# Four-layer linear-attention transformer with layer norms and a ternary feed-forward ending

A Trainium2 kernel in raw Bass, and a series of changes to it. Each change is traced through the code, then its result is given.

The kernel runs eight steps, one per layer and batch, and in each step after the first it also finishes the feed-forward half that the step before left for the other batch. A batch is handled as two pairs of 1024 columns. PE multiplies into a ring of four PSUM tiles, Scalar evaluates the table functions, Vector does the norms and splits, and Pool computes low parts. Values that need more precision are held as a high part `xh` and a low part `xl`, and both are multiplied. Counting semaphores order the engines: most producers raise a count once per pair or part, and most consumers wait for a number computed from the step and the pair.

## The inputs

The reference program's inputs, by name, type and shape:

~~~text
L0_attn_x: float32 [2, 2048, 128]
L0_attn_Wq: float32 [4, 128, 128]
L0_attn_bq: float32 [4, 128]
L0_attn_Wk: float32 [4, 128, 128]
L0_attn_bk: float32 [4, 128]
L0_attn_Wv: float32 [4, 128, 128]
L0_attn_bv: float32 [4, 128]
L0_attn_Wo: float32 [4, 128, 128]
L0_attn_bo: float32 [4, 128]
L0_attn_ln1_s: float32 [4, 128]
L0_attn_ln1_b: float32 [4, 128]
L0_attn_W1: float32 [4, 128, 512]
L0_attn_b1: float32 [4, 512]
L0_attn_W2: float32 [4, 512, 128]
L0_attn_b2: float32 [4, 128]
L0_attn_ln2_s: float32 [4, 128]
L0_attn_ln2_b: float32 [4, 128]
L0_ffn_W_fc: float32 [512, 128]
L0_ffn_ln_w: float32 [512]
L0_ffn_ln_b: float32 [512]
L0_ffn_W_proj: float32 [128, 512]
~~~

## The kernel

This version passes the check below. Parts that the changes do not touch are left out, as marked.

~~~python
from contextlib import ExitStack
import concourse.bass as bass
from concourse import mybir
P = 128
LAYERS = 4
BATCHES = 2
SEQ = 2048
TOKENS = BATCHES * SEQ
BANK = 512
PAIR = 2 * BANK
PAIRS = TOKENS // PAIR
PAIRS_PER_BATCH = PAIRS // BATCHES
FF = 512
FT = FF // P
ROW = 128
ROWS_PER_PAIR = PAIR // ROW
ROWS = PAIRS_PER_BATCH * ROWS_PER_PAIR
STEPS = LAYERS * BATCHES
LOW = 32
ZEPS = 1e-6
BLOCK_EPS = 1e-6
OUTER_EPS = 1e-5
# ... lines 23 to 25 left out
ALU = mybir.AluOpType
ACT = mybir.ActivationFunctionType
AX = mybir.AxisListType
WQ, WK, WV, WO, W1, W2 = 0, P, 2 * P, 3 * P, 4 * P, 4 * P + FF
PAR = W2 + FF
BQ, BK, BV, BO, LN1S, LN1B = range(6)
B2, LN2S, LN2B = range(3)
NATT, NOUT = 6, 3
LAYER_COLS = PAR + NATT + NOUT + FT
QKV = 3 * P
RSQRT_STEPS = 9
FOLD_STEPS = 7
RING = 4
ORDER = [("k", 0), ("v", 0), ("q", 0), ("k", 1), ("v", 1), ("q", 1), ("f", 0), ("fold", 0), ("o", 0), ("o", 1),
# ... lines 40 to 43 left out
OF_STEP_BEFORE = ("f", "c2", "v2", "r2")
HIDDEN = [[("h", p, j) for j in range(FT)] for p in range(PAIRS)]
TURNS = [("f2", 2), ("f2+", 2), ("cx", 0), ("cx", 1), ("f2", 3), ("f2+", 3), ("vx", 0), ("c2", 2), ("c2", 3),
# ... lines 47 to 51 left out
LAST = [key for key in TURNS if key[0][-1] != "+"]
def build(nc, x_in, layers_in, fc_in, proj_in, ffn_ln_in, out):
    with ExitStack() as ctx:
        def sb(name, shape, dt=F32):
            return ctx.enter_context(nc.sbuf_tensor(name, shape, dt))
        def sem(name):
            return ctx.enter_context(nc.semaphore(name))
# ... lines 59 to 108 left out
        tile = [ctx.enter_context(nc.psum_tensor(f"tile{n}", [P, PAIR], F32)) for n in range(RING)]
# ... lines 110 to 131 left out
        squares_of = {"1": sq1, "2": sq2, "x": sq1, "z": sq2}
        def cols(n, p):
            return slice(n * SEQ + p * PAIR, n * SEQ + (p + 1) * PAIR)
        def bank_cols(n, p, at, width):
            return slice(n * SEQ + p * PAIR + at, n * SEQ + p * PAIR + at + width)
        def ge(eng, sem, value):
            if not isinstance(value, int) or value > 0:
                eng.wait_ge(sem, value)
        def slot_of(key):
            return ORDER.index(key) % RING
        def last_slot_of(key):
            return LAST.index(key) % RING
        def reader(t, key):
            kind, p = key[0], key[1]
            of_t = 2 * t + p + 1
            of_b = 2 * (t - 1) + p + 1
            return {
                "k": (k_ready, of_t), "v": (kv_ready, of_t), "q": (q_max, of_t), "o": (o_once, of_t),
                "fold": (bias_ready, t + 1), "h": (h_ready, 2 * FT * t + p * FT + key[-1] + 1),
                "c1": (yc_ready["1"], of_t), "v1": (rsqrt["1"], (of_t - 1) * RSQRT_STEPS + 1),
                "r1": (x_norm["1"], 3 * t + 2 + p), "f": (f_ready, of_b), "c2": (yc_ready["2"], of_b),
                "v2": (rsqrt["2"], (t - 1) * RSQRT_STEPS + 1), "r2": (x_norm["2"], of_b),
            }[kind]
        def last_reader(key):
            kind, p = key[0], key[1]
            if kind == "h":
                return h_ready, 2 * FT * STEPS + p * FT + key[-1] + 1
            if kind[0] in "cvr" and kind[1] in "2xz":
                k = kind[1]
                first = 2 * STEPS - PAIRS if k == "2" else 0
                calls = STEPS - 1 if k == "2" else p
                return {"c": (yc_ready[k], first + p + 1), "v": (rsqrt[k], calls * RSQRT_STEPS + 1),
                        "r": (x_norm[k], first + p + 1)}[kind[0]]
            return {"f2": (f_ready, 2 * STEPS - PAIRS + p + 1), "f": (p_out, p + 1), "rf": (y_step, p + 1),
                    "g": (moment, 3 * p + 2)}[kind]
        block = ctx.enter_context(nc.Block())
        @block.sync
        def _(sp):
            def load_x(p):
                sp.dma_start(x[:, p * PAIR:(p + 1) * PAIR], x_in[:, p * PAIR:(p + 1) * PAIR]).then_inc(x_loaded[p], 16)
# ... lines 172 to 184 left out
            for n in range(BATCHES):
                sp.wait_ge(c_mm["2"], 2 * (STEPS - BATCHES + n) + 2)
                sp.dma_start(y[:, n * SEQ:(n + 1) * SEQ], x_in[:, n * SEQ:(n + 1) * SEQ]).then_inc(x_again[n], 16)
            for p in range(PAIRS):
                sp.wait_ge(x_norm["z"], p + 1)
                sp.dma_start(out[:, p * PAIR:(p + 1) * PAIR], x[:, p * PAIR:(p + 1) * PAIR]).then_inc(stored, 16)
            sp.wait_ge(stored, 16 * PAIRS)
        @block.gpsimd
        def _(pool):
# ... lines 194 to 199 left out
            pool.memset(rr3[:, :].bitcast(F32), 0.0).then_inc(const_ready, 1)
            pool.memset(ones[:, :], 1.0).then_inc(const_ready, 1)
            pool.memset(ones_ff[:, :], 1.0 / FF).then_inc(const_ready, 1)
            pool.wait_ge(zero_ready, 4)
            pool.affine_select(out=center[:, :], in_=center[:, :], compare_op=ALU.not_equal, fill=1.0 - 1.0 / P,
                               base=0, pattern=[[-1, P]], channel_multiplier=1).then_inc(const_ready, 1)
            pool.memset(slide[:, ROWS - 1:ROWS], 1.0 / P).then_inc(const_ready, 1)
            pool.memset(slide_ff[:, ROWS - 1:ROWS], 1.0 / FF).then_inc(const_ready, 1)
            pool.affine_select(out=pick[:, :, :], in_=pick[:, :, :], compare_op=ALU.not_equal, fill=1.0,
                               base=0, pattern=[[-1, ROWS], [0, P]], channel_multiplier=1).then_inc(zero_ready, 1)
            pool.wait_ge(zero_ready, 5)
            pool.affine_select(out=pick[:, :, :], in_=pick[:, :, :], compare_op=ALU.not_equal, fill=1.0,
                               base=-LOW, pattern=[[-1, ROWS], [0, P]], channel_multiplier=1).then_inc(const_ready, 1)
            for p in range(PAIRS_PER_BATCH, PAIRS):
                c = cols(p // 2, p % 2)
                pool.wait_ge(x_loaded[p], 16)
                pool.wait_ge(x_hi["2"], p)
                pool.tensor_copy(xh[:, c], x[:, c]).then_inc(x_hi["2"], 1)
                pool.wait_ge(x_hi["2"], p + 1)
                pool.wait_ge(x_lo["2"], p)
                pool.tensor_tensor(xl[:, c], x[:, c], xh[:, c].bitcast(F32), ALU.subtract).then_inc(x_lo["2"], 1)
            def low_sums(n, done):
                for p in range(PAIRS_PER_BATCH):
                    c = cols(n, p)
                    pool.wait_ge(y_hi["2"], done + p + 1)
                    pool.tensor_tensor(xl[:, c], y[:, c], xh[:, c].bitcast(F32), ALU.subtract).then_inc(y_lo["2"], 1)
            def low_parts(n, t):
                low_sums(n, 2 * (t - 1))
                for p in range(PAIRS_PER_BATCH):
                    pool.wait_ge(x_new["2"], 2 * (t - 1) + p + 1)
                    pool.tensor_tensor(xl[:, cols(n, p)], x[:, cols(n, p)], xh[:, cols(n, p)].bitcast(F32),
                                       ALU.subtract).then_inc(x_lo["2"], 1)
            with pool.Fori(0, LAYERS - 1) as i:
                low_parts(0, 2 * i + 1)
                low_parts(1, 2 * i + 2)
            low_sums(0, 2 * (STEPS - 2))
            low_sums(1, 2 * (STEPS - 1))
            for p in range(PAIRS):
                pool.wait_ge(h_ready, 2 * FT * STEPS + p * FT + 2)
                if p >= 2:
                    pool.wait_ge(g_mm, 2 * (p - 1))
                pool.tensor_tensor(kw[:, p % 2, :], h[:, p % 2, 0:PAIR], h[:, p % 2, PAIR:2 * PAIR],
                                   ALU.add).then_inc(g_part, 1)
                for j in range(2, FT):
                    pool.wait_ge(h_ready, 2 * FT * STEPS + p * FT + j + 1)
                    pool.wait_ge(g_part, p * (FT - 1) + j - 1)
                    pool.tensor_tensor(kw[:, p % 2, :], kw[:, p % 2, :], h[:, p % 2, j * PAIR:(j + 1) * PAIR],
                                       ALU.add).then_inc(g_part, 1)
        @block.scalar
        def _(act):
            def squares(k, slot, n, p, done, reuse=None):
                act.wait_ge(c_mm[k], done + 1)
                if reuse is not None:
                    act.wait_ge(var_mm[k], reuse)
                act.activation(squares_of[k][:, p, :], tile[slot][:, :], ACT.Square).then_inc(sq_ready[k], 1)
                act.activation(yc[:, cols(n, p)], tile[slot][:, :], ACT.Copy).then_inc(yc_ready[k], 1)
            def step(t, n, layer, left=True):
                def exps(p):
                    m = 2 * t + p
                    act.wait_ge(k_mm, m + 1)
                    act.activation(kw[:, p, :], tile[slot_of(("k", p))][:, :], ACT.Relu, bias=minus_b[:, 1:2],
                                   scale=-1.0).then_inc(k_neg, 1)
                    act.wait_ge(k_neg, m + 1)
                    act.activation(kw[:, p, :], kw[:, p, :], ACT.Exp, scale=-1.0).then_inc(k_exp, 1)
                    act.wait_ge(q_mm, m + 1)
                    act.activation(qw[:, p, :], tile[slot_of(("q", p))][:, :], ACT.Relu, bias=minus_b[:, 0:1],
                                   scale=-1.0).then_inc(q_neg, 1)
                    act.wait_ge(q_neg, m + 1)
                    act.activation(qw[:, p, :], qw[:, p, :], ACT.Exp, scale=-1.0).then_inc(q_exp, 1)
                def shares(p):
                    act.wait_ge(folded, t * FOLD_STEPS + 3)
                    act.wait_ge(q_max, 2 * t + p + 1)
                    act.activation(s[:, cols(n, p)], s[:, cols(n, p)], ACT.Ln, bias=1.0,
                                   scale=fold[:, 2:3]).then_inc(s_ln, 1)
                def shares_out(p):
                    act.wait_ge(s_ln, 2 * t + p + 1)
                    act.activation(s[:, cols(n, p)], s[:, cols(n, p)], ACT.Exp, scale=-1.0).then_inc(s_ready, 1)
                act.preload_act_table_set("natural_log_exp_and_others")
                act.wait_ge(b_ready, 2 * (layer + 1))
                exps(0)
                exps(1)
                shares(0)
                shares_out(0)
                shares(1)
                shares_out(1)
                def fed(p):
                    act.wait_ge(f_mm, 2 * (t - 1) + p + 1)
                    act.activation(a2[:, p, :], tile[slot_of(("f", p))][:, :], ACT.Gelu_apprx_tanh,
                                   bias=outp[:, B2:B2 + 1]).then_inc(f_ready, 1)
                def up(p, js):
                    for j in js:
                        act.wait_ge(h_mm, 2 * FT * t + p * FT + j + 1)
                        act.activation(h[:, p, j * PAIR:(j + 1) * PAIR], tile[slot_of(("h", p, j))][:, :],
                                       ACT.Gelu_apprx_tanh, bias=b1[:, j:j + 1]).then_inc(h_ready, 1)
                if left:
                    fed(0)
                act.wait_ge(bias_ready, t + 1)
                for p in range(2):
                    act.wait_ge(o_mm, 2 * t + p + 1)
                    act.activation(a1[:, p, :], tile[slot_of(("o", p))][:, :], ACT.Gelu_apprx_tanh,
                                   bias=bias_o[:, 0:1]).then_inc(o_once, 1)
                    act.wait_ge(o_once, 2 * t + p + 1)
                    act.activation(a1[:, p, :], a1[:, p, :], ACT.Gelu_apprx_tanh).then_inc(o_ready, 1)
                squares("1", slot_of(("c1", 0)), n, 0, 2 * t)
                if left:
                    squares("2", slot_of(("c2", 0)), 1 - n, 0, 2 * (t - 1))
                squares("1", slot_of(("c1", 1)), n, 1, 2 * t + 1)
                def first_high(p, at, width, turn):
                    c = bank_cols(n, p, at, width)
                    act.wait_ge(x_norm["1"], 3 * t + turn + 1)
                    act.activation(xh[:, c], yc[:, c], ACT.Identity, bias=att[:, LN1B:LN1B + 1]).then_inc(x_hi["1"], 1)
                first_high(0, 0, BANK, 0)
                if left:
                    fed(1)
                first_high(0, BANK, BANK, 1)
                up(0, [0, 1])
                first_high(1, 0, PAIR, 2)
                up(0, [2, 3])
                if left:
                    squares("2", slot_of(("c2", 1)), 1 - n, 1, 2 * (t - 1) + 1)
                up(1, range(FT))
            step(0, 0, 0, left=False)
            with act.Fori(0, LAYERS - 1) as i:
                step(2 * i + 1, 1, i)
                step(2 * i + 2, 0, i + 1)
            step(STEPS - 1, 1, LAYERS - 1)
            def last_fed(p):
                m = 2 * STEPS - PAIRS + p
                act.wait_ge(f_mm, m + 1)
                act.activation(a2[:, p % 2, :], tile[last_slot_of(("f2", p))][:, :], ACT.Gelu_apprx_tanh,
                               bias=outp[:, B2:B2 + 1]).then_inc(f_ready, 1)
            def last_squares(k, p):
                first = 2 * STEPS - PAIRS if k == "2" else 0
                squares(k, last_slot_of((f"c{k}", p)), p // 2, p % 2, first + p, 1 if k != "2" and p >= 2 else None)
            def last_hidden(p):
                q = p % 2
                for j in range(FT):
                    act.wait_ge(h_mm, 2 * FT * STEPS + p * FT + j + 1)
                    if p >= 2 and j == 0:
                        act.wait_ge(f_mm, 2 * STEPS + p - 1)
                        act.wait_ge(g_part, (p - 1) * (FT - 1))
                    act.activation(h[:, q, j * PAIR:(j + 1) * PAIR], tile[last_slot_of(("h", p, j))][:, :],
                                   ACT.Gelu).then_inc(h_ready, 1)
            def hidden_squares(p):
                q = p % 2
                if p >= 2:
                    act.wait_ge(s_sum, (p - 1) * (FT - 1))
                    act.wait_ge(g_mm, 2 * (p - 1))
                for j, square in enumerate((a1, qw, kk, a2)):
                    act.wait_ge(h_ready, 2 * FT * STEPS + p * FT + j + 1)
                    act.activation(square[:, q, :], h[:, q, j * PAIR:(j + 1) * PAIR], ACT.Square).then_inc(g_sq, 1)
            def projected(p):
                act.wait_ge(f_mm, 2 * STEPS + p + 1)
                act.activation(yc[:, cols(p // 2, p % 2)], tile[last_slot_of(("f", p))][:, :], ACT.Copy).then_inc(p_out, 1)
            last_fed(2)
            last_squares("x", 0)
# ... lines 356 to 378 left out
        def _(dve):
            def rsqrt_of(k, call, src, rows, high, low, eps, variance=None):
                base = call * RSQRT_STEPS
                v, f, r = (z[0:rows, :] for z in (vv, tf, ry))
                if variance is None:
                    dve.tensor_scalar(v, src, eps, None, ALU.add).then_inc(rsqrt[k], 1)
                else:
                    variance(rsqrt[k])
                dve.wait_ge(rsqrt[k], base + 1)
                dve.tensor_scalar(r.bitcast(I32), v.bitcast(I32), -0.5, float(0x5F3759DF), ALU.mult,
                                  ALU.add).then_inc(rsqrt[k], 1)
                dve.wait_ge(rsqrt[k], base + 2)
                dve.tensor_tensor(f, r, r, ALU.mult).then_inc(rsqrt[k], 1)
                dve.wait_ge(rsqrt[k], base + 3)
                dve.scalar_tensor_tensor(f, f, -0.5, v, ALU.mult, ALU.mult).then_inc(rsqrt[k], 1)
                dve.wait_ge(rsqrt[k], base + 4)
                dve.scalar_tensor_tensor(r, f, 1.5, r, ALU.add, ALU.mult).then_inc(rsqrt[k], 1)
                dve.wait_ge(rsqrt[k], base + 5)
                dve.tensor_tensor(f, r, r, ALU.mult).then_inc(rsqrt[k], 1)
                dve.wait_ge(rsqrt[k], base + 6)
                dve.tensor_tensor(f, f, v, ALU.mult).then_inc(rsqrt[k], 1)
                dve.wait_ge(rsqrt[k], base + 7)
                dve.scalar_tensor_tensor(f, f, -10.0 / 3, f, ALU.add, ALU.mult).then_inc(rsqrt[k], 1)
                dve.wait_ge(rsqrt[k], base + 8)
                dve.scalar_tensor_tensor(r, f, 5.0, r, ALU.add, ALU.mult).then_inc(rsqrt[k], 1)
                dve.wait_ge(rsqrt[k], base + RSQRT_STEPS)
                dve.tensor_scalar(high, r, 0.375, None, ALU.mult).then_inc(r_ready[k], 1)
                dve.wait_ge(r_ready[k], 2 * call + 1)
                dve.scalar_tensor_tensor(low, r, 0.375, high.bitcast(F32), ALU.mult, ALU.subtract).then_inc(r_ready[k], 1)
            def normed(k, c, rstd, pairs, done, scale, shift=None, parts=None):
                dve.wait_ge(r_mm[k], pairs)
                dve.wait_ge(yc_ready[k], pairs)
                dve.scalar_tensor_tensor(x[:, c], yc[:, c], scale, rstd, ALU.mult, ALU.mult).then_inc(x_norm[k], 1)
                dve.wait_ge(x_norm[k], done + 1)
                if parts is not None:
                    dve.tensor_scalar(xh[:, c], x[:, c], 0.0 if shift is None else shift, None, ALU.add).then_inc(x_hi[k], 1)
                    dve.wait_ge(x_hi[k], parts + 1)
                if shift is not None:
                    dve.tensor_scalar(x[:, c], x[:, c], shift, None, ALU.add).then_inc(x_new[k], 1)
            def split_sum(n, p, done):
                dve.wait_ge(y_ready["2"], done + 1)
                dve.tensor_copy(xh[:, cols(n, p)], y[:, cols(n, p)]).then_inc(y_hi["2"], 1)
            def split_low(k, c):
                dve.tensor_tensor(xl[:, c], x[:, c], xh[:, c].bitcast(F32), ALU.subtract).then_inc(x_lo[k], 1)
            def take_attention(layer):
                if isinstance(layer, int):
                    dve.wait_ge(att_in, 32)
                else:
                    dve.wait_ge(w_in, 16 * (layer + 1))
                dve.tensor_copy(wh[:, 0:QKV], raw[:, 0:QKV]).then_inc(w_hi, 1)
                dve.tensor_copy(att[:, :], raw[:, PAR:PAR + NATT]).then_inc(att_ready, 1)
                dve.tensor_copy(wo[:, :], raw[:, WO:WO + P]).then_inc(att_ready, 1)
                dve.wait_ge(w_hi, layer + 1)
                dve.tensor_tensor(wl[:, 0:QKV], raw[:, 0:QKV], wh[:, 0:QKV].bitcast(F32), ALU.subtract).then_inc(w_lo, 1)
                dve.wait_ge(att_ready, 2 * layer + 2)
                dve.tensor_scalar(minus_b[:, :], att[:, BQ:BK + 1], -1.0, None, ALU.mult).then_inc(b_ready, 1)
                dve.tensor_scalar(b_plus[:, :], att[:, BQ:BK + 1], 1.0, None, ALU.add).then_inc(b_ready, 1)
                dve.wait_ge(b_ready, 2 * (layer + 1))
            def take_up(layer):
                dve.wait_ge(w_in, 16 * (layer + 1))
                dve.tensor_copy(wh[:, QKV:], raw[:, W1:W1 + FF]).then_inc(w1_hi, 1)
                dve.wait_ge(w1_hi, layer + 1)
                dve.tensor_tensor(wl[:, QKV:], raw[:, W1:W1 + FF], wh[:, QKV:].bitcast(F32), ALU.subtract).then_inc(w1_lo, 1)
                dve.tensor_copy(b1[:, :], raw[:, PAR + NATT + NOUT:LAYER_COLS]).then_inc(w1_lo, 1)
            def take_down(layer):
                dve.tensor_copy(w2[:, :], raw[:, W2:W2 + FF]).then_inc(w2_ready, 1)
                dve.tensor_copy(outp[:, :], raw[:, PAR + NATT:PAR + NATT + NOUT]).then_inc(w2_ready, 1)
                dve.wait_ge(w2_ready, 2 * (layer + 1))
            def weight_means():
                dve.wait_ge(ffn_in, 48)
                for n, w in enumerate((fc, proj)):
                    dve.tensor_reduce(gam[:, n, 0:1], w, AX.X, ALU.add, apply_absolute_value=True).then_inc(gam_step, 1)
            def ternary():
                dve.wait_ge(gam_mm, 1)
                sums_of_w = tile[slot_of(("c2", 0))]
                for n, (w, z) in enumerate(((fc, tfc), (proj, pw))):
                    base = 5 * n
                    dve.tensor_scalar(gam[:, n, 1:2], sums_of_w[:, n:n + 1], 1.0 / (P * FF), 1e-6, ALU.mult,
                                      ALU.add).then_inc(tern_step, 1)
                    dve.wait_ge(tern_step, base + 1)
                    dve.tensor_scalar(gam[:, n, 2:3], gam[:, n, 1:2], 0.5, None, ALU.mult).then_inc(tern_step, 1)
                    dve.tensor_scalar(gam[:, n, 3:4], gam[:, n, 1:2], -0.5, None, ALU.mult).then_inc(tern_step, 1)
                    dve.wait_ge(tern_step, base + 3)
                    dve.tensor_scalar(tern, w, gam[:, n, 3:4], None, ALU.is_lt).then_inc(tern_step, 1)
# ... lines 463 to 465 left out
            def scaled_projection():
                dve.wait_ge(cb_mm, 1)
                dve.tensor_copy(cb[:, :], tile[slot_of(("f", 1))][:, 0:1]).then_inc(gam_step, 1)
                for j in range(FT):
                    dve.tensor_scalar(pw[:, j * P:(j + 1) * P], pw[:, j * P:(j + 1) * P], ffn_norm[:, j:j + 1], None,
                                      ALU.mult).then_inc(gam_step, 1)
                dve.wait_ge(gam_step, 3 + FT)
            def centered_projection():
                dve.wait_ge(pw_mm, 1)
                for j in range(FT):
                    dve.tensor_tensor(pw[:, j * P:(j + 1) * P], pw[:, j * P:(j + 1) * P], tile[slot_of(("v2", 1))][:, 0:P],
                                      ALU.subtract).then_inc(gam_step, 1)
            def step(t, n, layer, left=True, next_layer=None, last=False):
                def keys(p):
                    m = 2 * t + p
                    k_tile, v_tile = (tile[slot_of((z, p))] for z in "kv")
                    dve.wait_ge(k_exp, m + 1)
                    dve.tensor_scalar(kw[:, p, :], kw[:, p, :], -1.0, 1.0, ALU.add, ALU.add).then_inc(k_round, 1)
                    dve.wait_ge(k_round, m + 1)
                    dve.scalar_tensor_tensor(kk[:, p, :], k_tile[:, :], b_plus[:, 1:2], kw[:, p, :], ALU.add,
# ... lines 486 to 488 left out
                    dve.scalar_tensor_tensor(kk[:, p, :], v_tile[:, :], att[:, BV:BV + 1], kk[:, p, :], ALU.add,
                                             ALU.mult, accum_out=kvsum[:, p:p + 1]).then_inc(kv_ready, 1)
                def queries(p):
                    m = 2 * t + p
                    q_tile = tile[slot_of(("q", p))]
                    dve.wait_ge(q_exp, m + 1)
                    dve.tensor_scalar(qw[:, p, :], qw[:, p, :], -1.0, 1.0, ALU.add, ALU.add).then_inc(q_round, 1)
                    dve.wait_ge(q_round, m + 1)
                    dve.scalar_tensor_tensor(s[:, cols(n, p)], q_tile[:, :], b_plus[:, 0:1], qw[:, p, :], ALU.add,
                                             ALU.max).then_inc(q_max, 1)
                def fold_kv():
                    base = t * FOLD_STEPS
                    col = [fold[:, c:c + 1] for c in range(FOLD_STEPS)]
                    dve.wait_ge(kv_ready, 2 * t + 2)
                    dve.tensor_tensor(col[0], ksum[:, 0:1], ksum[:, 1:2], ALU.add).then_inc(folded, 1)
                    dve.tensor_tensor(col[1], kvsum[:, 0:1], kvsum[:, 1:2], ALU.add).then_inc(folded, 1)
                    dve.wait_ge(folded, base + 2)
                    dve.tensor_scalar(col[2], col[0], 1.0 / ZEPS, None, ALU.mult).then_inc(folded, 1)
                    dve.tensor_scalar(col[3], col[0], 2.0 ** -30, None, ALU.max).then_inc(folded, 1)
                    dve.wait_ge(folded, base + 4)
                    dve.reciprocal(col[4], col[3]).then_inc(folded, 1)
                    dve.wait_ge(folded, base + 5)
                    dve.tensor_tensor(col[5], col[1], col[4], ALU.mult).then_inc(folded, 1)
                    dve.wait_ge(folded, base + 6)
                    dve.tensor_scalar(wo_kv[:, :], wo[:, :], col[5], -1.0, ALU.mult, ALU.mult).then_inc(folded, 1)
                def constant_part():
                    dve.wait_ge(fold_mm, t + 1)
                    dve.tensor_tensor(bias_o[:, :], tile[slot_of(("fold", 0))][:, 0:1], att[:, BO:BO + 1],
                                      ALU.add).then_inc(bias_ready, 1)
                b = 1 - n
                keys(0)
                queries(0)
                keys(1)
                fold_kv()
                queries(1)
                constant_part()
                if n == 0:
                    take_up(layer)
                def second_sum(p):
                    dve.wait_ge(f_ready, 2 * (t - 1) + p + 1)
                    dve.tensor_tensor(y[:, cols(b, p)], a2[:, p, :], x[:, cols(b, p)], ALU.add).then_inc(y_ready["2"], 1)
                    split_sum(b, p, 2 * (t - 1) + p)
                def second_rsqrt():
                    dve.wait_ge(var_mm["2"], t)
                    rsqrt_of("2", t - 1, tile[slot_of(("v2", 1))][0:ROWS_PER_PAIR, 0:ROW], ROWS_PER_PAIR,
                             rr2[0:ROWS_PER_PAIR, 1, :], rr2[LOW:LOW + ROWS_PER_PAIR, 1, :], BLOCK_EPS)
                def second_norm(p):
                    m = 2 * (t - 1) + p
                    normed("2", cols(b, p), tile[slot_of(("r2", p))][:, :], m + 1, m, outp[:, LN2S:LN2S + 1],
                           outp[:, LN2B:LN2B + 1], None if last else PAIRS + m)
                def first_scaled(p, at, width):
                    c = bank_cols(n, p, at, width)
                    dve.wait_ge(r_mm["1"], 2 * t + p + 1)
                    dve.wait_ge(yc_ready["1"], 2 * t + p + 1)
                    dve.scalar_tensor_tensor(yc[:, c], yc[:, c], att[:, LN1S:LN1S + 1], tile[slot_of(("r1", p))][:, at:at + width],
                                             ALU.mult, ALU.mult).then_inc(x_norm["1"], 1)
                def first_shifted(p, at, width, turn):
                    c = bank_cols(n, p, at, width)
                    dve.wait_ge(x_norm["1"], 3 * t + turn + 1)
                    dve.tensor_scalar(x[:, c], yc[:, c], att[:, LN1B:LN1B + 1], None, ALU.add).then_inc(x_new["1"], 1)
                def first_low(p, at, width, turn):
                    dve.wait_ge(x_new["1"], 3 * t + turn + 1)
                    dve.wait_ge(x_hi["1"], 3 * t + turn + 1)
                    split_low("1", bank_cols(n, p, at, width))
                if left:
                    second_sum(0)
                else:
                    weight_means()
                for p in range(2):
                    dve.wait_ge(o_ready, 2 * t + p + 1)
                    dve.tensor_tensor(y[:, cols(n, p)], a1[:, p, :], x[:, cols(n, p)], ALU.add).then_inc(y_ready["1"], 1)
                if not left:
                    ternary()
                    scaled_projection()
                for p, rows, rr in ((0, ROWS_PER_PAIR, rr2[:, 0, :]), (1, ROWS, rr1)):
                    dve.wait_ge(var_mm["1"], 2 * t + p + 1)
                    rsqrt_of("1", 2 * t + p, tile[slot_of(("v1", p))][0:rows, 0:ROW], rows, rr[0:rows, :],
                             rr[LOW:LOW + rows, :], BLOCK_EPS)
                first_scaled(0, 0, BANK)
                first_shifted(0, 0, BANK, 0)
# ... lines 569 to 585 left out
                if n == 0:
                    if left:
                        dve.wait_ge(x_new["2"], 2 * t)
                    take_down(layer)
            take_attention(0)
            for p in range(PAIRS_PER_BATCH):
                dve.wait_ge(x_loaded[p], 16)
                dve.tensor_copy(xh[:, cols(0, p)], x[:, cols(0, p)]).then_inc(x_hi["2"], 1)
                dve.wait_ge(x_hi["2"], p + 1)
                split_low("2", cols(0, p))
            step(0, 0, 0, left=False)
# ... lines 597 to 600 left out
            def last_sum(p):
                c = cols(p // 2, p % 2)
                dve.wait_ge(f_ready, 2 * STEPS - PAIRS + p + 1)
                dve.tensor_tensor(y[:, c], a2[:, p % 2, :], x[:, c], ALU.add).then_inc(y_ready["2"], 1)
                split_sum(p // 2, p % 2, 2 * STEPS - PAIRS + p)
            def outer_sum(p):
                c = cols(p // 2, p % 2)
                if p % 2 == 0:
                    dve.wait_ge(x_again[p // 2], 16)
                dve.wait_ge(x_new["2"], 2 * STEPS - PAIRS + p + 1)
                dve.tensor_tensor(y[:, c], y[:, c], x[:, c], ALU.add).then_inc(y_ready["x"], 1)
            def rsqrt_rows(k, b, call, eps):
                dve.wait_ge(var_mm[k], call + 1)
                rr = (rr1, rr3)[b]
                rsqrt_of(k, call, tile[last_slot_of((f"v{k}", b))][0:ROWS, 0:ROW], ROWS, rr[0:ROWS, :],
                         rr[LOW:LOW + ROWS, :], eps)
            def last_second(p):
                m = 2 * STEPS - PAIRS + p
                normed("2", cols(p // 2, p % 2), tile[last_slot_of(("r2", p))][:, :], m + 1, m, outp[:, LN2S:LN2S + 1],
                       outp[:, LN2B:LN2B + 1])
            def outer(p):
                c = cols(p // 2, p % 2)
                normed("x", c, tile[last_slot_of(("rx", p))][:, :], p + 1, p, 1.0, parts=p)
                split_low("x", c)
            def last_norm(p):
                normed("z", cols(p // 2, p % 2), tile[last_slot_of(("rz", p))][:, :], p + 1, p, 1.0)
            def square_sum(p):
                for j, square in enumerate((qw, kk, a2)):
                    m = p * (FT - 1) + j
                    dve.wait_ge(g_sq, p * FT + j + 2)
                    if j > 0:
                        dve.wait_ge(s_sum, m)
                    dve.tensor_tensor(a1[:, p % 2, :], a1[:, p % 2, :], square[:, p % 2, :], ALU.add).then_inc(s_sum, 1)
            def hidden_rsqrt(p):
                dve.wait_ge(g_mm, 2 * (p + 1))
                g = tile[last_slot_of(("g", p))][0:ROWS_PER_PAIR, :]
                m, v = mu[0:ROWS_PER_PAIR, :], vv[0:ROWS_PER_PAIR, :]
                def variance(done):
                    dve.tensor_copy(m, g[:, 0:ROW]).then_inc(moment, 1)
                    dve.tensor_scalar(v, g[:, BANK:BANK + ROW], OUTER_EPS, None, ALU.add).then_inc(moment, 1)
                    dve.wait_ge(moment, 3 * p + 2)
                    dve.tensor_tensor(m, m, m, ALU.mult).then_inc(moment, 1)
                    dve.wait_ge(moment, 3 * p + 3)
                    dve.tensor_tensor(v, v, m, ALU.subtract).then_inc(done, 1)
                rsqrt_of("g", p, None, ROWS_PER_PAIR, rr2[0:ROWS_PER_PAIR, p % 2, :],
                         rr2[LOW:LOW + ROWS_PER_PAIR, p % 2, :], OUTER_EPS, variance)
            def fed_forward(p):
                c = cols(p // 2, p % 2)
                dve.wait_ge(rf_mm, p + 1)
                dve.wait_ge(p_out, p + 1)
                dve.tensor_tensor(yc[:, c], yc[:, c], tile[last_slot_of(("rf", p))][:, :], ALU.mult).then_inc(y_step, 1)
                dve.wait_ge(y_step, p + 1)
                dve.scalar_tensor_tensor(y[:, c], yc[:, c], cb[:, 0:1], x[:, c], ALU.add, ALU.add).then_inc(y_ready["z"], 1)
            outer_sum(0)
            outer_sum(1)
# ... lines 656 to 687 left out
        def _(pe):
            def halves(slot):
                return [(tile[slot][:, c * BANK:(c + 1) * BANK], c * BANK) for c in range(PAIR // BANK)]
            def part(n, p, at):
                return slice(n * SEQ + p * PAIR + at, n * SEQ + p * PAIR + at + BANK)
            def centered(k, slot, n, p, ready):
                for dst, at in halves(slot):
                    c = part(n, p, at)
                    if k != "2":
                        pe.wait_ge(y_ready[k], ready)
                        mm = pe.matmul(dst, center[:, :].bitcast(F32), y[:, c], start=True, stop=True)
                        continue
                    pe.wait_ge(y_hi[k], ready)
                    pe.matmul(dst, center[:, :], xh[:, c], start=True, stop=False)
                    pe.wait_ge(y_lo[k], ready)
                    mm = pe.matmul(dst, center[:, :], xl[:, c], start=False, stop=True)
                mm.then_inc(c_mm[k], 1)
            def mean_rows(dst, weights, rows, src, row0, first, last):
                for r in range(ROWS_PER_PAIR):
                    at = ROWS - 1 - row0 - r
                    mm = pe.matmul(dst, weights[:, at:at + rows], src[:, r * ROW:(r + 1) * ROW],
                                   start=first and r == 0, stop=last and r == ROWS_PER_PAIR - 1)
                return mm
            def spread(slot, rr, rows, row0):
                for r in range(ROWS_PER_PAIR):
                    mm = pe.matmul(tile[slot][:, r * ROW:(r + 1) * ROW], pick[0:LOW + rows, row0 + r, :], rr,
                                   start=True, stop=True)
                return mm
            def weight_sums(slot):
                pe.wait_ge(const_ready, 9)
                pe.wait_ge(gam_step, 2)
                for n in range(2):
                    mm = pe.matmul(tile[slot][:, n:n + 1], ones[:, :], gam[:, n, 0:1], start=True, stop=True)
                mm.then_inc(gam_mm, 1)
            def projected_ln_b(slot):
                pe.wait_ge(tern_step, 10)
                for j in range(FT):
                    mm = pe.matmul(tile[slot][:, 0:1], pw[:, j * P:(j + 1) * P], ffn_norm[:, FT + j:FT + j + 1],
                                   start=(j == 0), stop=(j == FT - 1))
                mm.then_inc(cb_mm, 1)
            def projection_means(slot):
                pe.wait_ge(gam_step, 3 + FT)
                for j in range(FT):
                    mm = pe.matmul(tile[slot][:, 0:P], ones_ff[:, :], pw[:, j * P:(j + 1) * P], start=(j == 0),
                                   stop=(j == FT - 1))
                mm.then_inc(pw_mm, 1)
            def step(t, n, layer, left=True):
                def absent(key):
                    return key is None or not left and key[0] in OF_STEP_BEFORE
                def free(key):
# ... lines 738 to 741 left out
                    if at < 0 and earlier[0] == "r2":
                        pe.wait_ge(x_hi["2"], 2 * t + earlier[1] + 1)
                    elif at < 0 and earlier[0] == "v2":
                        pass
# ... lines 746 to 765 left out
                def qkv(p):
                    for name, w0, done in (("k", WK, k_mm), ("v", WV, v_mm), ("q", WQ, q_mm)):
                        product([free((name, p))], [w0], p, done, lambda half: (x_hi["2"], 2 * t + p + 1),
                                lambda half: (x_lo["2"], 2 * t + p + 1))
                def up(p, js):
                    pe.wait_ge(w1_lo, 2 * layer + 2)
                    product([free(("h", p, j)) for j in js], [QKV + j * P for j in js], p, h_mm,
                            lambda half: (x_hi["1"], 3 * t + (half + 1 if p == 0 else 3)),
                            lambda half: (x_lo["1"], 3 * t + (half + 1 if p == 0 else 3)))
                def down(p, half):
                    if half == 0:
                        free(("f", p))
                        pe.wait_ge(h_ready, 2 * FT * (t - 1) + (p + 1) * FT)
                    dst, at = halves(slot_of(("f", p)))[half]
                    for j in range(FT):
                        mm = pe.matmul(dst, w2[:, j * P:(j + 1) * P], h[:, p, j * PAIR + at:j * PAIR + at + BANK],
                                       start=(j == 0), stop=(j == FT - 1))
                    if half == 1:
                        mm.then_inc(f_mm, 1)
                def attention_out():
                    slot = free(("fold", 0))
                    pe.wait_ge(folded, (t + 1) * FOLD_STEPS)
                    pe.matmul(tile[slot][:, 0:1], wo[:, :], fold[:, 5:6], start=True, stop=True).then_inc(fold_mm, 1)
                    for p in range(2):
                        slot = free(("o", p))
                        pe.wait_ge(s_ready, 2 * t + p + 1)
                        for dst, at in halves(slot):
                            mm = pe.matmul(dst, wo_kv[:, :], s[:, part(n, p, at)], start=True, stop=True)
                        mm.then_inc(o_mm, 1)
                def first_variance(p):
                    slot = free(("v1", p))
                    joint = p == 1 and left
                    rows = ROWS if p == 1 else ROWS_PER_PAIR
                    dst = tile[slot][0:rows, 0:ROW]
                    if joint:
                        pe.wait_ge(sq_ready["2"], 2 * (t - 1) + 1)
                        mean_rows(dst, slide, rows, sq2[:, 0, :], ROWS_PER_PAIR, True, False)
                    pe.wait_ge(sq_ready["1"], 2 * t + p + 1)
                    mean_rows(dst, slide, rows, sq1[:, p, :], 0, not joint, True).then_inc(var_mm["1"], 1)
                def second_variance():
                    slot = free(("v2", 1))
                    pe.wait_ge(sq_ready["2"], 2 * (t - 1) + 2)
                    mean_rows(tile[slot][0:ROWS_PER_PAIR, 0:ROW], slide, ROWS_PER_PAIR, sq2[:, 1, :], 0,
                              True, True).then_inc(var_mm["2"], 1)
                def first_rstd(p):
                    slot = free(("r1", p))
                    pe.wait_ge(r_ready["1"], 2 * (2 * t + p + 1))
                    if p == 0:
                        mm = spread(slot, rr2[:, 0, :], ROWS_PER_PAIR, 0)
                    else:
                        mm = spread(slot, rr1[:, :], ROWS, 0)
                    mm.then_inc(r_mm["1"], 1)
                def second_rstd(p):
                    slot = free(("r2", p))
                    if p == 0:
                        pe.wait_ge(r_ready["1"], 4 * (t + 1))
                        mm = spread(slot, rr1[:, :], ROWS, ROWS_PER_PAIR)
                    else:
                        pe.wait_ge(r_ready["2"], 2 * t)
                        mm = spread(slot, rr2[:, 1, :], ROWS_PER_PAIR, 0)
                    mm.then_inc(r_mm["2"], 1)
                def first_centered(p):
                    centered("1", free(("c1", p)), n, p, 2 * t + p + 1)
                def second_centered(p):
                    centered("2", free(("c2", p)), 1 - n, p, 2 * (t - 1) + p + 1)
# ... lines 831 to 931 left out
            def freed(slot, key):
                at = LAST.index(key) - RING
                if at >= 0:
                    pe.wait_ge(*last_reader(LAST[at]))
                    return
                while ORDER[at] is None:
                    at -= RING
                pe.wait_ge(*reader(STEPS - 1, ORDER[at]))
            for key in TURNS:
                last(key)
def kernel(**inputs):
# ... lines 943 to 961 left out
    args = [nc.dram_tensor(n, v.shape, mybir.dt.from_np(v.dtype), kind="ExternalInput").ap() for n, v in arrays.items()]
    out = nc.dram_tensor("out_t", (P, TOKENS), F32, kind="ExternalOutput").ap()
# ... lines 964 to 967 left out
~~~

## The check

Each version is built for the chip and then run in the instruction-level simulator with its race detector on. The run must end, and the outputs must be finite and agree with the reference within bounds. A version can fail by a data race (a PSUM bank conflict among them), a semaphore race, a deadlock, NaN or inf, wrong values, a read of memory that it has not written, or a refusal by the build. The simulator fills memory that was never written with NaN and refuses most reads of bytes that still belong to an earlier tile.

## Change 1, to the kernel above

~~~diff
--- before.py
+++ after.py
@@ -227,6 +227,7 @@
                 low_sums(n, 2 * (t - 1))
                 for p in range(PAIRS_PER_BATCH):
                     pool.wait_ge(x_new["2"], 2 * (t - 1) + p + 1)
+                    pool.wait_ge(x_hi["2"], PAIRS + 2 * (t - 1) + p + 1)
                     pool.tensor_tensor(xl[:, cols(n, p)], x[:, cols(n, p)], xh[:, cols(n, p)].bitcast(F32),
                                        ALU.subtract).then_inc(x_lo["2"], 1)
             with pool.Fori(0, LAYERS - 1) as i:
@@ -253,7 +254,7 @@
                     act.wait_ge(var_mm[k], reuse)
                 act.activation(squares_of[k][:, p, :], tile[slot][:, :], ACT.Square).then_inc(sq_ready[k], 1)
                 act.activation(yc[:, cols(n, p)], tile[slot][:, :], ACT.Copy).then_inc(yc_ready[k], 1)
-            def step(t, n, layer, left=True):
+            def step(t, n, layer, left=True, last=False):
                 def exps(p):
                     m = 2 * t + p
                     act.wait_ge(k_mm, m + 1)
@@ -322,7 +323,7 @@
             with act.Fori(0, LAYERS - 1) as i:
                 step(2 * i + 1, 1, i)
                 step(2 * i + 2, 0, i + 1)
-            step(STEPS - 1, 1, LAYERS - 1)
+            step(STEPS - 1, 1, LAYERS - 1, last=True)
             def last_fed(p):
                 m = 2 * STEPS - PAIRS + p
                 act.wait_ge(f_mm, m + 1)
@@ -534,8 +535,18 @@
                              rr2[0:ROWS_PER_PAIR, 1, :], rr2[LOW:LOW + ROWS_PER_PAIR, 1, :], BLOCK_EPS)
                 def second_norm(p):
                     m = 2 * (t - 1) + p
-                    normed("2", cols(b, p), tile[slot_of(("r2", p))][:, :], m + 1, m, outp[:, LN2S:LN2S + 1],
-                           outp[:, LN2B:LN2B + 1], None if last else PAIRS + m)
+                    c = cols(b, p)
+                    rstd, scale, shift = tile[slot_of(("r2", p))][:, :], outp[:, LN2S:LN2S + 1], outp[:, LN2B:LN2B + 1]
+                    if p == 0:
+                        dve.wait_ge(r_mm["2"], m + 1)
+                        dve.wait_ge(yc_ready["2"], m + 1)
+                        dve.scalar_tensor_tensor(yc[:, c], yc[:, c], scale, rstd, ALU.mult, ALU.mult).then_inc(x_norm["2"], 1)
+                        dve.wait_ge(x_norm["2"], m + 1)
+                        dve.tensor_scalar(x[:, c], yc[:, c], shift, None, ALU.add).then_inc(x_new["2"], 1)
+                    else:
+                        if not last:
+                            dve.wait_ge(x_hi["2"], PAIRS + m)
+                        normed("2", c, rstd, m + 1, m, scale, shift, None if last else PAIRS + m)
                 def first_scaled(p, at, width):
                     c = bank_cols(n, p, at, width)
                     dve.wait_ge(r_mm["1"], 2 * t + p + 1)
~~~

Vector's `second_norm(0)` now writes the scaled product to `yc` and the shifted sum to `x` without writing `xh`, its pair 1 and Pool's `low_parts` gain `x_hi["2"]` waits, and Scalar's `step` takes an unused `last`. Two things are to be checked: whether every awaited count of `x_hi["2"]` is reached, and whether `xh` for pair 0 holds the high part of the new `x` when read.

`x_hi["2"]` gets four increments at the start: Vector raises it for pairs 0 and 1, Pool for pairs 2 and 3. After that, each `normed("2", ...)` call with `parts` adds one. The new branch for `p == 0` raises `x_norm["2"]` and `x_new["2"]` only. In step 1, `second_norm(1)` has m = 1 and begins with `dve.wait_ge(x_hi["2"], PAIRS + m)`, a wait for 5. The increment that would make 5 stands behind this wait on Vector's own queue, so the count stays at 4.

The others join the circle. Pool's `low_parts(0, 1)` waits for 4 + 0 + 0 + 1 = 5. PE's `qkv(0)` of step 2 asks for 2 * 2 + 0 + 1 = 5, so `k_mm` is not raised and Scalar stops in `exps(0)`.

For the second place, `split_sum` last filled pair 0 of `xh` with the high part of `y`, and the new branch leaves it there. This is a second fault. Pool's subtraction and PE's product both stand behind count 5, so the deadlock is met first.

Verdict: it deadlocks.

Result: the version deadlocked.

~~~text
DeadlockException: Deadlock detected!
simulate(): machine quiescent with 22 timeline(s) still parked — deadlock:
  core 0 I-1178: parked on SemWait { wait: SyncWait { sync_type: semaphore, id: 199, ant_name: Some("x_hi_2"), wait_mode: sem_ge_reg, wait_value: None, wait_reg: Some("DVE_tmp_1174") }, receive_overhead_ns: 11 }
  core 0 I-147: parked on SemWait { wait: SyncWait { sync_type: semaphore, id: 199, ant_name: Some("x_hi_2"), wait_mode: sem_ge_reg, wait_value: None, wait_reg: Some("Pool_tmp_144") }, receive_overhead_ns: 35 }
  core 0 I-150: parked on DeviceAcquire { device: Engine { engine: Pool, component: WAIT_STAGE }, role: OTHER, parts: DeviceParts { mask: 65535, mode: 0 } }
  core 0 I-2557: parked on DeviceAcquire { device: Engine { engine: PE, component: WAIT_STAGE }, role: OTHER, parts: DeviceParts { mask: 65535, mode: 0 } }
[cut]
~~~

## Change 2, to the kernel above

This one passes the check and is taken as given; a later change starts from it.

~~~diff
--- before.py
+++ after.py
@@ -227,6 +227,7 @@
                 low_sums(n, 2 * (t - 1))
                 for p in range(PAIRS_PER_BATCH):
                     pool.wait_ge(x_new["2"], 2 * (t - 1) + p + 1)
+                    pool.wait_ge(x_hi["2"], PAIRS + 2 * (t - 1) + p + 1)
                     pool.tensor_tensor(xl[:, cols(n, p)], x[:, cols(n, p)], xh[:, cols(n, p)].bitcast(F32),
                                        ALU.subtract).then_inc(x_lo["2"], 1)
             with pool.Fori(0, LAYERS - 1) as i:
@@ -253,7 +254,7 @@
                     act.wait_ge(var_mm[k], reuse)
                 act.activation(squares_of[k][:, p, :], tile[slot][:, :], ACT.Square).then_inc(sq_ready[k], 1)
                 act.activation(yc[:, cols(n, p)], tile[slot][:, :], ACT.Copy).then_inc(yc_ready[k], 1)
-            def step(t, n, layer, left=True):
+            def step(t, n, layer, left=True, last=False):
                 def exps(p):
                     m = 2 * t + p
                     act.wait_ge(k_mm, m + 1)
@@ -317,12 +318,16 @@
                 up(0, [2, 3])
                 if left:
                     squares("2", slot_of(("c2", 1)), 1 - n, 1, 2 * (t - 1) + 1)
+                if left and not last:
+                    c = cols(1 - n, 0)
+                    act.wait_ge(x_norm["2"], 2 * (t - 1) + 1)
+                    act.activation(xh[:, c], yc[:, c], ACT.Identity, bias=outp[:, LN2B:LN2B + 1]).then_inc(x_hi["2"], 1)
                 up(1, range(FT))
             step(0, 0, 0, left=False)
             with act.Fori(0, LAYERS - 1) as i:
                 step(2 * i + 1, 1, i)
                 step(2 * i + 2, 0, i + 1)
-            step(STEPS - 1, 1, LAYERS - 1)
+            step(STEPS - 1, 1, LAYERS - 1, last=True)
             def last_fed(p):
                 m = 2 * STEPS - PAIRS + p
                 act.wait_ge(f_mm, m + 1)
@@ -534,8 +539,18 @@
                              rr2[0:ROWS_PER_PAIR, 1, :], rr2[LOW:LOW + ROWS_PER_PAIR, 1, :], BLOCK_EPS)
                 def second_norm(p):
                     m = 2 * (t - 1) + p
-                    normed("2", cols(b, p), tile[slot_of(("r2", p))][:, :], m + 1, m, outp[:, LN2S:LN2S + 1],
-                           outp[:, LN2B:LN2B + 1], None if last else PAIRS + m)
+                    c = cols(b, p)
+                    rstd, scale, shift = tile[slot_of(("r2", p))][:, :], outp[:, LN2S:LN2S + 1], outp[:, LN2B:LN2B + 1]
+                    if p == 0:
+                        dve.wait_ge(r_mm["2"], m + 1)
+                        dve.wait_ge(yc_ready["2"], m + 1)
+                        dve.scalar_tensor_tensor(yc[:, c], yc[:, c], scale, rstd, ALU.mult, ALU.mult).then_inc(x_norm["2"], 1)
+                        dve.wait_ge(x_norm["2"], m + 1)
+                        dve.tensor_scalar(x[:, c], yc[:, c], shift, None, ALU.add).then_inc(x_new["2"], 1)
+                    else:
+                        if not last:
+                            dve.wait_ge(x_hi["2"], PAIRS + m)
+                        normed("2", c, rstd, m + 1, m, scale, shift, None if last else PAIRS + m)
                 def first_scaled(p, at, width):
                     c = bank_cols(n, p, at, width)
                     dve.wait_ge(r_mm["1"], 2 * t + p + 1)
~~~

## Change 3, to the kernel above

~~~diff
--- before.py
+++ after.py
@@ -253,7 +253,7 @@
                     act.wait_ge(var_mm[k], reuse)
                 act.activation(squares_of[k][:, p, :], tile[slot][:, :], ACT.Square).then_inc(sq_ready[k], 1)
                 act.activation(yc[:, cols(n, p)], tile[slot][:, :], ACT.Copy).then_inc(yc_ready[k], 1)
-            def step(t, n, layer, left=True):
+            def step(t, n, layer, left=True, last=False):
                 def exps(p):
                     m = 2 * t + p
                     act.wait_ge(k_mm, m + 1)
@@ -317,12 +317,16 @@
                 up(0, [2, 3])
                 if left:
                     squares("2", slot_of(("c2", 1)), 1 - n, 1, 2 * (t - 1) + 1)
+                if left and not last:
+                    c = cols(1 - n, 0)
+                    act.wait_ge(x_norm["2"], 2 * (t - 1) + 1)
+                    act.activation(xh[:, c], yc[:, c], ACT.Identity, bias=outp[:, LN2B:LN2B + 1]).then_inc(x_hi["2"], 1)
                 up(1, range(FT))
             step(0, 0, 0, left=False)
             with act.Fori(0, LAYERS - 1) as i:
                 step(2 * i + 1, 1, i)
                 step(2 * i + 2, 0, i + 1)
-            step(STEPS - 1, 1, LAYERS - 1)
+            step(STEPS - 1, 1, LAYERS - 1, last=True)
             def last_fed(p):
                 m = 2 * STEPS - PAIRS + p
                 act.wait_ge(f_mm, m + 1)
~~~

Scalar's `step` gains an activation that writes `xh` for pair 0 of the other batch from `yc` and raises `x_hi["2"]`, except in the first step and, since the final call passes `last=True`, in the last. Two things are to be checked: whether `x_hi["2"]` rises exactly once for each pair that its waiters count, and whether `yc` holds the scaled, normalized value when Scalar reads it for `xh`.

For pair 0, `normed` raises `x_norm["2"]` with the product, waits for that count, then writes `xh[:, c]` and raises `x_hi["2"]`. The diff leaves this in place. In step 1 `n` is 1, so Scalar's new instruction writes the same columns, `cols(0, 0)`. Its wait is `x_norm["2"]` at 1, which is also the count that releases Vector's write. That count covers the product and not the `xh` write after it, and no wait ahead of Vector's write in `normed` covers Scalar's new instruction. Two engines write the same 1024 columns with no order between them, which is a data race.

Pair 0 now also lifts `x_hi["2"]` from 4 to 6. Pair 1's own wait, `parts + 1` = 4 + 1 + 1 = 6, can then pass before pair 1 has raised anything. This second fault comes later, because it needs the increments that the racing writes carry.

At the second place, `normed` puts the product in `x[:, c]`, so `yc` still holds the unscaled copy from `squares`. Scalar's value is therefore not the high part of `x`.

Verdict: it fails with a data race.

Result: the version failed with a data race.

~~~text
RaceCondition: Single-core race (core 0)
WRITE(xh) without proper synchronization with prior op WRITE(xh) which is DVE instruction #144, but this WRITE is only synchronized with DVE instructions through #143.
Prior Instruction I-1101 : DVE TensorScalarPtr wait:S[x_norm_2]>=R[DVE_tmp_957] out=[dt.float32r@xh_set:[[4096, 128], [1, 1024]]] in=[dt.float32@x_set:[[4096, 128], [1, 1024]], dt.float32@outp_set+2:[[3, 128], [1, 1]]] op0=AluOpType.add reverse0=False op1=AluOpType.bypass reverse1=False apply_transpose=False is_tensor_scalar_addr=False is_scalar_tensor_tensor=False is_tensor_tensor_scan=False negate_second_output=False  update:S[x_hi_2]++1
[cut]
~~~

## Change 4, on top of change 2

~~~diff
--- before.py
+++ after.py
@@ -327,7 +327,7 @@
             with act.Fori(0, LAYERS - 1) as i:
                 step(2 * i + 1, 1, i)
                 step(2 * i + 2, 0, i + 1)
-            step(STEPS - 1, 1, LAYERS - 1, last=True)
+            step(STEPS - 1, 1, LAYERS - 1)
             def last_fed(p):
                 m = 2 * STEPS - PAIRS + p
                 act.wait_ge(f_mm, m + 1)
~~~

The final call of Scalar's `step` no longer passes `last=True`, so in that step Scalar also writes `xh` for pair 0 of batch 0 and raises `x_hi["2"]`. Two things are to be checked: whether this write of `xh` is ordered against every other access to those columns, including the one in `outer(0)`, and whether no later wait on `x_hi["2"]` is met early by the added increment.

In step 7 `n` is 1, so the added instruction writes `xh[:, cols(0, 0)]`. `split_sum` filled these columns earlier, and Pool's `low_sums(0, 2 * (STEPS - 2))` and PE's `centered` read them. PE waits for `y_lo["2"]` at 13 before it raises `c_mm["2"]` to 13, and Scalar's `squares("2", ...)` for pair 0 waits for that 13 ahead of the new write. Afterwards `outer(0)` overwrites the columns behind `dve.wait_ge(yc_ready[k], pairs)` with k = "x" and pairs = 1. `last_squares("x", 0)` raises that count later on Scalar's queue, which the Trainium skill's page "PSUM — Partial Sum Buffer" calls strict FIFO.

`x_hi["2"]` gets 4 increments at the start and 2 in each of steps 1 to 6, so 16. In step 6, `second_norm(1)` waits for 16 before Vector can raise `x_norm["2"]` to 13 in step 7, so the added increment is the 17th. The version it starts from ends with 16, so its waits ask for no more.

Scalar's wait for 13 is met: the `p == 0` branch raises `x_norm["2"]` whatever `last` is, and PE's `step` takes no `last`.

Verdict: it passes the check.

Result: the version passed the check.
